# A change to a kernel

A Trainium2 kernel in raw Bass. Each change is traced through the code before it is run; then its result is given, and at the end why.

## The inputs

From the reference program:

~~~python
kernel_name = 'mk_decoder_preln_d1_seqx_r4_81d2ee'
~~~

The reference program's inputs, by name, type and shape:

~~~text
x: float32 [4, 512, 512]
ctx_2048: float32 [4, 512, 512]
L0_attn_q_w: float32 [512, 512]
L0_attn_q_b: float32 [512]
L0_attn_k_w: float32 [512, 512]
L0_attn_k_b: float32 [512]
L0_attn_v_w: float32 [512, 512]
L0_attn_v_b: float32 [512]
L0_attn_o_w: float32 [512, 512]
L0_attn_o_b: float32 [512]
L0_ffn_W_up: float32 [512, 512]
L0_ffn_W_down: float32 [512, 512]
L0_ffn_W_gate: float32 [8, 512]
L0_ffn_W_expert: float32 [512, 512]
~~~

## The kernel

This version passes the check below. Parts that the changes do not touch are left out, as marked.

~~~python
from contextlib import ExitStack
import concourse.bass as bass
from concourse import mybir
ALU = mybir.AluOpType
ACT = mybir.ActivationFunctionType
F32 = mybir.dt.float32
F32R = mybir.dt.float32r
BF16 = mybir.dt.bfloat16
B, T, D, NH = 4, 512, 512, 16
HD = D // NH
PART = 128
NT = T // PART
KC = D // PART
PAIRS = NH // 2
NE = 8
SCALE = HD ** -0.5
EPS = 1e-5
MASKED = -1.0e38
BIG = 3.0e38
RS = 3 * HD
OFF = [PART * q * (q + 1) // 2 for q in range(NT + 1)]
T_ACT, T_DVE = (0, 1, 4, 5), (2, 3, 6, 7)
QL, QH, KH, KL = range(4)
def f32(ap):
    return ap.bitcast(F32)
def wait_alone(eng, sem, value, passed):
    eng.wait_ge(sem, value)
    eng.sem_inc(passed, 1)
def need(eng, sem, value):
    if value > 0:
        eng.wait_ge(sem, value)
NPS, NGS = B * PAIRS, B * KC
NP, NG = 2 * NPS, 2 * NGS
FIRST = -4
ORDER = "s" * 14 + "cscscc" + "c" * 12
IS_SELF = [k == "s" for k in ORDER]
RANK = [ORDER[:G].count(ORDER[G]) for G in range(NG)]
SELF_AT = [G for G in range(NG) if IS_SELF[G]]
CROSS_AT = [G for G in range(NG) if not IS_SELF[G]]
SELF_END = 2 * SELF_AT[-1] + 3
WQ, WK, WV, WO = range(4)
UP, EXPERT, DOWN, HID = WV, WQ, WK, WO
GSTEPS = NT + 5
GATE_AT, UP_AT, TURN_AT, EXP_AT, DOWN_AT, UNITS = 8, 12, 13, 28, 44, 60
RING = 6
L_PV = {KC * b - 3: b for b in range(1, B)}
NS, NTB = 3, 2
FEED = tuple(PAIRS * (PAIRS * (f + B + 1) + 2) + 4 + 4 * (f // 2) for f in range(B))
def own(G):
    return 0 <= G < NG and IS_SELF[G]
def other(G):
    return 0 <= G < NG and not IS_SELF[G]
def own_rank(P):
    return 2 * RANK[P // 2] + P % 2
def feed_start(f):
    return FEED[f]
def stats_slots(j):
    z = PAIRS * PAIRS * (j - 1)
    if j <= B:
        z -= 2 * PAIRS if j == B else 0
        return [z - 8, z - 7, z, z + 1]
    if j == B + 2:
        return [z + 24, z + 25, z + 28, z + 29]
    return [z + 1, z + 5, z + 9, z + 13] if j == B + 1 else [z - 7, z - 3, z + 1, z + 5]
def norm_slots(j):
    z = PAIRS * PAIRS * (j - 1)
    if j < B:
        return [z + 16, z + 17, z + 24, z + 25]
    if j == B:
        return [z + 2, z + 3, z + 5, z + 6]
    if j == B + 2:
        return [z + 32, z + 33, z + 36, z + 37]
    return [z + 28, z + 29, z + 32, z + 33]
def f_stats_slots(f):
    z = PAIRS * (PAIRS * (f + B + 1) + 1)
    return [z + 1, z + 2, z + 4, z + 5]
def f_norm_slots(f):
    z = PAIRS * (PAIRS * (f + B + 1) + 2)
    return [z, z + 1, z + 2, z + 3]
END = (feed_start(B - 1) + UNITS) // PAIRS + 1
def plan():
    jobs = []
    def put(key, step, slot, slots, held=0):
        jobs.append((PAIRS * step + slot, slots, held, key))
    for n, G in enumerate(SELF_AT):
        put(("Q", n), 2 * G - 4, 4 if n and n % KC == 0 else 0, 4)
        put(("K", n), 2 * G - 3, 0, 4)
    for b in range(B):
        for t in range(NT):
            if b:
                put(("V", b, t), PAIRS * b - 3 + t, 4, 4)
                if t:
                    put(("L", b, t), PAIRS * b - 5, 4 + t + t // 3, 1)
            else:
                put(("V", b, t), t - 2, 4, 4)
            if b == B - 1:
                put(("O", b, t), SELF_END + min(t, 2), 4 * (t // 3), 4)
            elif b == B - 2:
                put(("O", b, t), (25, 28, 29, 29)[t], 4 * (t // 3), 4)
            else:
                put(("O", b, t), PAIRS * (b + 1) + 1 + t, 4 if t < 2 else 0, 4)
    for f in range(B):
        u = feed_start(f)
        put(("FG", f), 0, u + GATE_AT, 4, 3)
        for m in range(KC):
            if f < B - 1:
                put(("FL", f, m), 0, u + 1 + 2 * m, 1)
            put(("FU", f, m), 0, u + UP_AT + 4 * m, 4)
            put(("FE", f, m), 0, u + EXP_AT + 4 * m, 4)
            put(("FD", f, m), 0, u + DOWN_AT + 4 * m, 4)
    jobs.sort(key=lambda job: job[0])
    last, free = [None] * 2, [-10 ** 6] * 2
    bank_of, before, running, ended = {}, {}, {}, {}
    for z, slots, held, key in jobs:
        n = free.index(min(free))
        assert free[n] <= z
        bank_of[key], before[key] = n, last[n]
        last[n], free[n] = key, z + slots + held
        for part in range(slots):
            running.setdefault(z + part, []).append((key, part))
        ended.setdefault(z + slots, []).append(key)
    for b in range(1, B):
        z, key = PAIRS * (PAIRS * b - 5) + 4, ("L", b, 0)
        bank_of[key] = 2
        running.setdefault(z, []).append((key, 0))
        ended.setdefault(z + 1, []).append(key)
    for m in range(KC):
        key = ("FL", B - 1, m)
        bank_of[key] = 3 + m
        ended.setdefault(feed_start(B - 1) + 2 + m, []).append(key)
    spans = [sorted((z, z + slots + held, key) for z, slots, held, key in jobs if bank_of[key] == n) for n in range(2)]
    users = {n: [(z, end, key) for z, end, key in spans[n]] for n in range(2)}
    latest = {("t", n): None for n in range(NTB)}
    stamp = {("t", n): -10 ** 6 + n for n in range(NTB)}
    turn_bank, turn_before = {}, {}
    for P in range(NP):
        for i in range(PAIRS):
            z = PAIRS * P + i
            choice = [("t", n) for n in range(NTB)]
            for n in range(2):
                if z > PAIRS and all(end + 2 <= z or start >= z + 4 for start, end, key in users[n] if key[0] != "T"):
                    choice.append(("m", n))
            at = {c: max([start for start, end, key in users[c[1]] if start < z], default=-10 ** 6) if c[0] == "m" else stamp[c]
                  for c in choice}
            best = min(choice, key=lambda c: at[c])
            turn_bank[P, i] = best
            if best[0] == "t":
                turn_before[P, i] = latest[best]
                latest[best], stamp[best] = ("T", P, i), z
            else:
                users[best[1]].append((z, z + 1, ("T", P, i)))
    for n in range(2):
        prior = None
        for start, end, key in sorted(users[n]):
            if key[0] == "T":
                turn_before[key[1:]] = prior
            else:
                before[key] = prior
            prior = key
    return bank_of, before, running, ended, turn_bank, turn_before
BANK_OF, BEFORE, RUNNING, ENDED, TURN_BANK, TURN_BEFORE = plan()
def decoder_block(nc, dram):
    w_in = [dram[n].rearrange("(c p) n -> p c n", p=PART) for n in ("qT", "kT", "vT", "oT")]
    x_in, x2, ctx_v, out = (dram[n].rearrange("(b t p) n -> b p t n", b=B, p=PART) for n in ("x", "x2", "ctx", "out"))
    ctx_k = dram["ctxT"].rearrange("(b c p) n -> b p c n", b=B, p=PART)
    with ExitStack() as ctx:
        def sb(name, shape, dt=F32):
            return ctx.enter_context(nc.sbuf_tensor(name, shape, dt))
        def sem(name):
            return ctx.enter_context(nc.semaphore(name))
        def bank(name):
            return ctx.enter_context(nc.psum_tensor(name, [PART, T], F32))
        w_hi = sb("w_hi", [PART, 4, KC, D], F32R)
        w_lo = sb("w_lo", [PART, 4, KC, D], F32R)
        h_hi, h_lo = w_hi[:, HID], w_lo[:, HID]
        xT_hi = sb("xT_hi", [PART, KC, T], F32R)
        xT_lo = sb("xT_lo", [PART, KC, T], F32R)
        stage = sb("stage", [PART, 2, 4, T], F32R)
        stack = sb("stack", [PART, 2, 2, 2, T], F32R)
        V = [sb("V0", [PART, NT, D]), sb("V1", [PART, NT, D])]
        xln = V[0]
        probs = sb("probs", [PART, 3, OFF[NT]])
        prob = [sb(f"prob{kb}", [PART, 4, T - PART * kb]) for kb in range(NT)]
        xt = sb("xt", [PART, NT, D])
        xres = sb("xres", [PART, NT, D])
        kraw = sb("kraw", [PART, 2, T])
        cv = sb("cv", [PART, 2, NT, PART])
        cn = sb("cn", [PART, T])
        row = sb("row", [PART, T])
        o_bias, lg = row, row
        ident = sb("ident", [PART, PART])
        mask = sb("mask", [PART, T])
        neg_half = sb("neg_half", [PART, NT])
        bias = sb("bias", [PART, 3, KC])
        g_raw = sb("g_raw", [PART, KC, NE])
        g_hi = sb("g_hi", [PART, KC, PART], F32R)
        g_lo = sb("g_lo", [PART, KC, PART], F32R)
        negmax = sb("negmax", [PART, 2, 2, NT])
        rowsum = sb("rowsum", [PART, 2, 2, NT])
        rsum = sb("rsum", [PART, 2, 2, NT])
        c_rowsum = sb("c_rowsum", [PART, 3, NT, 4])
        c_rsum = sb("c_rsum", [PART, 2, NT, 4])
        stats = sb("stats", [PART, NT, 6])
        mv = sb("mv", [PART, NT, 2])
        veps = sb("veps", [PART, NT])
        rstd = sb("rstd", [PART, NT])
        f_stats = sb("f_stats", [PART, NT, 6])
        f_mv = sb("f_mv", [PART, NT, 2])
        f_veps = sb("f_veps", [PART, NT])
        f_rstd = sb("f_rstd", [PART, NT])
        logits = sb("logits", [PART, NT, NE])
        top = sb("top", [PART, NT, 8])
        gap, e2, den, rw1, rw2, rw = (sb(n, [PART, NT]) for n in ("gap", "e2", "den", "rw1", "rw2", "rw"))
        with nc.sbuf_tensor("cx", [PART, RING, 2, T], F32R) as cx:
            pass
        res2, f_xln, res1 = sb("res2", [PART, NT, D]), sb("f_xln", [PART, NT, D]), sb("res1", [PART, NT, D])
        RES = [xt, res1, res2, xres]
        raw = [probs.rearrange("p h n -> p (h n)")[:, 0:KC * D].rearrange("p (c n) -> p c n", c=KC),
               prob[0], xres, V[1]]
        f_raw = {UP: V[1], EXPERT: V[1], DOWN: V[1]}
        s_bank = [bank(f"s{i}") for i in range(NS)]
        t_bank = [bank(f"t{i}") for i in range(NTB)]
        pv_bank = bank("pv")
        m_bank = [bank("m0"), bank("m1")]
        first_bank = [*m_bank, pv_bank, t_bank[0]]
        x_loaded = [sem(f"x_loaded{t}") for t in range(NT)]
        w_loaded = [[sem(f"w_loaded{i}{c}") for c in range(KC)] for i in range(4)]
        w_hi_done = [sem(f"w_hi_done{i}") for i in range(4)]
        w_lo_done = [sem(f"w_lo_done{i}") for i in range(4)]
        wq_rest = sem("wq_rest")
        f_loaded = {UP: sem("up_loaded"), EXPERT: sem("expert_loaded"), DOWN: sem("down_loaded")}
        f_hi_done, f_lo_done = sem("f_hi_done"), sem("f_lo_done")
        small_in, made = sem("small_in"), sem("made")
        g_loaded, g_cleared, g_hi_done, g_lo_done = sem("g_loaded"), sem("g_cleared"), sem("g_hi_done"), sem("g_lo_done")
        res_loaded, res_biased = sem("res_loaded"), sem("res_biased")
        x2_stored = [sem(f"x2_stored{b}") for b in range(B - 1)]
        v_loaded, y_stored = [sem("v_loaded0"), sem("v_loaded1")], sem("y_stored")
        kraw_in = [sem("kraw_in0"), sem("kraw_in1")]
        stack_in = [[sem(f"stack_in{i}{h}") for h in range(2)] for i in range(2)]
        ln_stat, ln_mv, ln_eps, ln_rstd, ln_done = (sem(n) for n in ("ln_stat", "ln_mv", "ln_eps", "ln_rstd", "ln_done"))
        lnt_mm, lnt_hi, lnt_lo = sem("lnt_mm"), sem("lnt_hi"), sem("lnt_lo")
        q_mm, q_hi, q_lo = sem("q_mm"), sem("q_hi"), sem("q_lo")
        k_mm, k_hi, k_lo = sem("k_mm"), sem("k_hi"), sem("k_lo")
        ck_hi, ck_lo = sem("ck_hi"), sem("ck_lo")
        v_mm, v_out, o_mm, o_out = sem("v_mm"), sem("v_out"), sem("o_mm"), sem("o_out")
        s_mm, s_max, p_exp = sem("s_mm"), sem("s_max"), sem("p_exp")
        r_done, p_done = sem("r_done"), sem("p_done")
        t_mm, t_act, t_dve = sem("t_mm"), sem("t_act"), sem("t_dve")
        pv_done, cx_hi_done, cx_lo_done, cn_done = sem("pv_done"), sem("cx_hi_done"), sem("cx_lo_done"), sem("cn_done")
        cr_done, c_mm, c_mul, c_out = sem("cr_done"), sem("c_mm"), sem("c_mul"), sem("c_out")
        f_stat, f_mv_done, f_eps, f_rstd_done, f_ln = (sem(n) for n in ("f_stat", "f_mv_done", "f_eps", "f_rstd_done",
                                                                        "f_ln"))
        fl_mm, fl_hi, fl_lo = sem("fl_mm"), sem("fl_hi"), sem("fl_lo")
        gate_mm, lg_done, gate_t, gate_out, g_step, e2_done = (sem(n) for n in ("gate_mm", "lg_done", "gate_t", "gate_out",
                                                                                "g_step", "e2_done"))
        up_mm, h_hi_done, h_lo_done = sem("up_mm"), sem("h_hi_done"), sem("h_lo_done")
        exp_mm, exp_out, down_mm, y_done = sem("exp_mm"), sem("exp_out"), sem("down_mm"), sem("y_done")
        block = ctx.enter_context(nc.Block())
        def copied(P, i):
            if i in T_ACT:
                return t_act, len(T_ACT) * P + T_ACT.index(i) + 1
            return t_dve, len(T_DVE) * P + T_DVE.index(i) + 1
        def emptied(key):
            kind, n, m = key if len(key) == 3 else (*key, 0)
            if kind == "T":
                return copied(n, m)
            return {"L": (lnt_lo, KC * n + m + 1), "Q": (q_lo, SELF_AT[n] + 1 if kind == "Q" else 0), "K": (k_lo, n + 1), "V": (v_out, NT * n + m + 1),
                    "O": (o_out, NT * n + m + 1), "FL": (fl_lo, KC * n + m + 1),
                    "FG": (gate_out, n + 1), "FU": (h_lo_done, KC * n + m + 1), "FE": (exp_out, NT * n + m + 1),
                    "FD": (y_done, NT * n + m + 1)}[kind]
        def score_tile(P, i):
            return s_bank[(PAIRS * P + i) % NS][:, 0:PART * (i % NT + 1)]
        def turned_tile(P, i):
            kind, n = TURN_BANK[P, i]
            return (t_bank if kind == "t" else m_bank)[n][:, 0:T - PART * (i % NT)]
        def out_bank(key):
            return [*m_bank, pv_bank, *s_bank, *t_bank][BANK_OF[key]]
        def chunk(c):
            return slice(PART * c, PART * c + PART)
        @block.sync
        def _(sp):
            def load_x(dst, src):
                for t in range(NT):
                    sp.dma_start(dst[:, t, :], src[:, t, :]).then_inc(x_loaded[t], 16)
            def load_stack(P):
                G = P // 2
                sp.wait_ge(q_lo, G + 1)
                sp.wait_ge(k_lo if IS_SELF[G] else ck_lo, RANK[G] + 1)
                for h in range(2):
                    need(sp, s_mm, PAIRS * (P - 2) + NT * (h + 1))
                    j = 2 * (P % 2) + h
                    src = stage[HD * j:HD * j + HD, G % 2]
                    for r, pick in enumerate((slice(QH, KH + 1), slice(QH, KL + 1, 2), slice(QL, KH + 1, 2))):
                        sp.dma_start(f32(stack[HD * r:HD * r + HD, P % 2, h, :, :]), f32(src[:, pick, :]))\
                            .then_inc(stack_in[P % 2][h], 16)
            def load_kraw(G):
                n = RANK[G]
                need(sp, ck_lo, n - 1)
                sp.dma_start(kraw[:, n % 2, :], ctx_k[n // KC, :, n % KC, :]).then_inc(kraw_in[n % 2], 16)
            def load_values(G):
                n = RANK[G]
                if n >= 2:
                    sp.wait_ge(pv_done, NT * (CROSS_AT[n - 2] + 1))
                sp.dma_start(cv[:, n % 2, :, :], ctx_v[n // KC][:, :, chunk(n % KC)]).then_inc(v_loaded[n % 2], 16)
            def load_weight(name, slot):
                sp.dma_start(f_raw[slot][:, :, :], dram[name].rearrange("(c p) n -> p c n", p=PART))\
                    .then_inc(f_loaded[slot], 16)
            load_x(xt, x_in[0])
            for i in (WQ, WK):
                for c in range(KC):
                    sp.dma_start(raw[i][:, c, :], w_in[i][:, c, :]).then_inc(w_loaded[i][c], 16)
            for i, name in enumerate(("q_b", "k_b", "v_b")):
                sp.dma_start(bias[:, i, :], dram[name]).then_inc(small_in, 16)
            for i in (WV, WO):
                for c in range(KC):
                    sp.dma_start(raw[i][:, c, :], w_in[i][:, c, :]).then_inc(w_loaded[i][c], 16)
            sp.dma_start(o_bias[:, :], dram["o_b"].broadcast_to([PART, D])).then_inc(small_in, 16)
            sp.dma_start(g_raw[:, :, :], dram["gT"].rearrange("(c p) e -> p c e", p=PART)).then_inc(g_loaded, 16)
            for s in range(FIRST, END):
                if 0 <= s + 2 < NP:
                    load_stack(s + 2)
                b, p = divmod(s, PAIRS)
                if p == 4 and b + 2 < B:
                    sp.wait_ge(lnt_mm, KC * (b + 2))
                    load_x(xt, x_in[b + 2])
                if s == 1:
                    sp.wait_ge(w_lo_done[WV], KC)
                    sp.dma_start(xres[:, :, :], x_in[0]).then_inc(res_loaded, 16)
                if p == 5 + b // 3 and 1 <= b < B:
                    sp.wait_ge(o_out, NT * b)
                    sp.dma_start(x2[b - 1], xres[:, :, :]).then_inc(x2_stored[b - 1], 16)
                if p == 6 + b // 3 and 1 <= b < B:
                    sp.wait_ge(x2_stored[b - 1], 16)
                    sp.dma_start(xres[:, :, :], x_in[b]).then_inc(res_loaded, 16)
                if s == 20:
                    sp.wait_ge(lnt_mm, KC * B)
                    load_x(xt, x2[0])
                if s == 30:
                    sp.wait_ge(o_mm, NT * 3)
                    sp.wait_ge(x2_stored[1], 16)
                    load_x(res1, x2[1])
                if s % 2 == 0 and other(s // 2 + 3):
                    load_kraw(s // 2 + 3)
                if s % 2 == 1 and other((s + 1) // 2):
                    load_values((s + 1) // 2)
                if s == SELF_END:
                    sp.wait_ge(pv_done, NT * (SELF_AT[-1] + 1))
                    load_weight("upT", UP)
                if s == SELF_END + 3:
                    sp.wait_ge(f_lo_done, KC)
                    load_weight("expert", EXPERT)
                    sp.wait_ge(o_mm, NT * B)
                    sp.wait_ge(x2_stored[2], 16)
                    load_x(res2, x2[2])
                if s == SELF_END + 6:
                    sp.wait_ge(f_lo_done, 2 * KC)
                    load_weight("downT", DOWN)
                for f in range(B - 1):
                    if s == (feed_start(f) + UNITS) // PAIRS + 1:
                        sp.wait_ge(y_done, NT * (f + 1))
                        sp.dma_start(out[f], RES[f][:, :, :]).then_inc(y_stored, 16)
            for t in range(NT):
                sp.wait_ge(y_done, NT * (B - 1) + t + 1)
                sp.dma_start(out[B - 1][:, t, :], RES[B - 1][:, t, :]).then_inc(y_stored, 16)
            sp.wait_ge(y_stored, 16 * (B - 1 + NT))
        @block.tensor
        def _(pe):
            def scores(P, i):
                h, qb = divmod(i, NT)
                if qb == 0:
                    pe.wait_ge(stack_in[P % 2][h], 48 * (P // 2 + 1))
                need(pe, s_max, PAIRS * P + i - NS + 1)
                N = PART * (qb + 1)
                nc.tensor.matmul(score_tile(P, i), stack[0:RS, P % 2, h, 0, chunk(qb)],
                                 stack[0:RS, P % 2, h, 1, 0:N], start=True, stop=True).then_inc(s_mm, 1)
            def turn(P, i):
                h, kb = divmod(i, NT)
                if kb == 0:
                    if own(P // 2):
                        pe.wait_ge(p_done, PAIRS * own_rank(P) + NT * (h + 1))
                    else:
                        pe.wait_ge(p_exp, PAIRS * P + NT * (h + 1))
                if TURN_BEFORE[P, i] is not None:
                    pe.wait_ge(*emptied(TURN_BEFORE[P, i]))
                dst = turned_tile(P, i)
                for qb in range(kb, NT):
                    mm = nc.tensor.transpose(dst[:, chunk(qb - kb)],
                                             probs[:, (2 * P + h) % 3, OFF[qb] + PART * kb:OFF[qb] + PART * kb + PART],
                                             ident[:, :])
                mm.then_inc(t_mm, 1)
            def left(G):
                if IS_SELF[G]:
                    pe.wait_ge(cx_lo_done, RANK[G] + 1)
                else:
                    pe.wait_ge(c_mul, RANK[G] + 1)
            def values(G, kb):
                n = RANK[G]
                if kb == 0:
                    if G == 0:
                        pe.wait_ge(lnt_lo, KC)
                    if G in L_PV:
                        pe.wait_ge(lnt_lo, KC * L_PV[G] + 1)
                    if G > 0:
                        left(G - 1)
                    if other(G + 2):
                        pe.wait_ge(q_lo, G + 3)
                    if not IS_SELF[G]:
                        pe.wait_ge(v_loaded[n % 2], 16 * (n // 2 + 1))
                if IS_SELF[G]:
                    pe.wait_ge(v_out, NT * (n // KC) + kb + 1)
                    v = V[n // KC % 2][:, kb, chunk(n % KC)]
                else:
                    v = cv[:, n % 2, kb, :]
                pe.wait_ge(*copied(2 * G + 1, NT + kb))
                for j in range(4):
                    mm = nc.tensor.matmul(pv_bank[HD * j:HD * j + HD, PART * kb:T], v[:, HD * j:HD * j + HD],
                                          prob[kb][:, j, :], start=(kb == 0), stop=(kb == NT - 1))
                mm.then_inc(pv_done, 1)
            def three(dst, lhs, rhs, c):
                nc.tensor.matmul(dst, lhs[1], rhs[0], start=(c == 0), stop=False)
                nc.tensor.matmul(dst, lhs[0], rhs[1], start=False, stop=False)
                return nc.tensor.matmul(dst, lhs[0], rhs[0], start=False, stop=(c == KC - 1))
            def bank_for(key):
                if BANK_OF[key] == 2:
                    left(KC * key[1] - 4)
                elif BEFORE[key] is not None:
                    pe.wait_ge(*emptied(BEFORE[key]))
                else:
                    pe.wait_ge(lnt_lo, BANK_OF[key] + 1)
            def turn_x(dst, src, c):
                for t in range(NT):
                    mm = nc.tensor.transpose(dst[:, chunk(t)], src[:, t, chunk(c)], ident[:, :])
                return mm
            def fill(key, c):
                kind, n = key[0], key[1]
                m = key[2] if len(key) == 3 else 0
                dst = out_bank(key)[:, :]
                if c == 0:
                    bank_for(key)
                if kind == "L":
                    if m == 0:
                        pe.wait_ge(ln_done, NT * (n + 1))
                    turn_x(dst, xt, m).then_inc(lnt_mm, 1)
                elif kind in ("Q", "K"):
                    w = WQ if kind == "Q" else WK
                    if n == 0 and kind == "Q" and c >= 2:
                        pe.wait_ge(wq_rest, c - 1)
                    elif n == 0:
                        pe.wait_ge(w_lo_done[w], c + 1)
                    if kind == "Q" and n % KC == 0:
                        pe.wait_ge(lnt_lo, KC * (n // KC) + c + 1)
                    mm = three(dst, (w_hi[:, w, c, chunk(n % KC)], w_lo[:, w, c, chunk(n % KC)]),
                               (xT_hi[:, c, :], xT_lo[:, c, :]), c)
                    if c == KC - 1:
                        mm.then_inc(q_mm if kind == "Q" else k_mm, 1)
                elif kind == "V":
                    if n == 0 and m == 0:
                        pe.wait_ge(w_lo_done[WV], c + 1)
                    mm = three(dst, (xT_hi[:, c, chunk(m)], xT_lo[:, c, chunk(m)]), (w_hi[:, WV, c, :], w_lo[:, WV, c, :]), c)
                    if c == KC - 1:
                        mm.then_inc(v_mm, 1)
                elif kind == "O":
                    if n == 0 and m == 0:
                        pe.wait_ge(w_lo_done[WO], c + 1)
                    if m == 0:
                        pe.wait_ge(cx_lo_done, KC * n + c + 1)
                    part = cx[:, (KC * n + c) % RING]
                    mm = three(dst, (part[:, 0, chunk(m)], part[:, 1, chunk(m)]), (w_hi[:, WO, c, :], w_lo[:, WO, c, :]), c)
                    if c == KC - 1:
                        mm.then_inc(o_mm, 1)
                elif kind == "FL":
                    if m == 0:
                        pe.wait_ge(f_ln, NT * (n + 1))
                    turn_x(dst, f_xln, m).then_inc(fl_mm, 1)
                elif kind == "FG":
                    pe.wait_ge(fl_lo, KC * n + c + 1)
                    if n == 0 and c == 0:
# ... lines 478 to 502 left out
            def queries(G):
                n = RANK[G]
                left(G - 3)
                if n % KC == 0:
                    pe.wait_ge(ln_done, NT * (B + n // KC + 1))
                turn_x(pv_bank, xln, n % KC).then_inc(q_mm, 1)
            def back(G):
                pe.wait_ge(cn_done, RANK[G] + 1)
                for t in range(NT):
                    mm = nc.tensor.transpose(pv_bank[:, chunk(t)], cn[:, chunk(t)], ident[:, :])
                mm.then_inc(c_mm, 1)
            def turn_last():
                f = B - 1
                for t in range(NT):
                    pe.wait_ge(f_ln, NT * f + t + 1)
                    for m in range(KC):
                        dst = out_bank(("FL", f, m))
                        mm = nc.tensor.transpose(dst[:, chunk(t)], f_xln[:, t, chunk(m)], ident[:, :])
                        if t == NT - 1:
                            mm.then_inc(fl_mm, 1)
            def turn_gate(f):
                pe.wait_ge(lg_done, f + 1)
                dst = out_bank(("FG", f))
                for t in range(NT):
                    mm = nc.tensor.transpose(dst[:, chunk(t)], lg[:, chunk(t)], ident[:, :])
                mm.then_inc(gate_t, 1)
# ... lines 529 to 557 left out
        def _(dve):
            def top_of(P, i):
                h, qb = divmod(i, NT)
                N = PART * (qb + 1)
                dve.wait_ge(s_mm, PAIRS * P + i + 1)
                nc.vector.tensor_tensor_reduce(probs[:, (2 * P + h) % 3, OFF[qb]:OFF[qb + 1]], score_tile(P, i),
                                               mask[:, T - N:T], -SCALE, BIG, ALU.add, ALU.min,
                                               negmax[:, P % 2, h, qb:qb + 1]).then_inc(s_max, 1)
            def turned(P, i):
                h, kb = divmod(i, NT)
                dve.wait_ge(t_mm, PAIRS * P + i + 1)
                if P % 2 == 0:
                    need(dve, pv_done, NT * (P // 2 - 1) + kb + 1)
                nc.vector.tensor_copy(prob[kb][:, 2 * (P % 2) + h, :], turned_tile(P, i)).then_inc(t_dve, 1)
            def recip(P, h):
                dve.wait_ge(p_exp, PAIRS * P + NT * (h + 1))
                nc.vector.reciprocal(rsum[:, P % 2, h, :], rowsum[:, P % 2, h, :]).then_inc(r_done, 1)
            def c_recip(G):
                dve.wait_ge(p_exp, PAIRS * 2 * (G + 1))
                nc.vector.reciprocal(c_rsum[:, G % 2, :, :], c_rowsum[:, G % 3, :, :]).then_inc(cr_done, 1)
            def ln_stats(j, t):
                if j == 2 * B - 1:
                    dve.wait_ge(o_out, NT * B)
                else:
                    dve.wait_ge(x_loaded[t], 16 * (j + 1))
                src = xt if j < B else RES[j - B]
                nc.vector.bn_stats(stats[:, t, :], src[:, t, :]).then_inc(ln_stat, 1)
                dve.wait_ge(ln_stat, NT * j + t + 1)
                nc.vector.bn_aggr(mv[:, t, :], stats[:, t, :]).then_inc(ln_mv, 1)
            def f_stats_of(f, t):
                if t == 0:
                    dve.wait_ge(c_out, KC * (f + 1))
                nc.vector.bn_stats(f_stats[:, t, :], RES[f][:, t, :]).then_inc(f_stat, 1)
                dve.wait_ge(f_stat, NT * f + t + 1)
                nc.vector.bn_aggr(f_mv[:, t, :], f_stats[:, t, :]).then_inc(f_mv_done, 1)
            def split_lo(i, c):
                dve.wait_ge(w_hi_done[i], c + 1)
                nc.vector.tensor_tensor(w_lo[:, i, c, :], raw[i][:, c, :], f32(w_hi[:, i, c, :]), ALU.subtract)\
                    .then_inc(w_lo_done[i], 1)
            def ln_norm(j, t):
                if t == 0:
                    dve.wait_ge(ln_rstd, j + 1)
                    if j == B:
                        dve.wait_ge(pv_done, NT * KC * (B - 1))
                    if j > B:
                        dve.wait_ge(q_mm, CROSS_AT[KC * (j - B) - 1] + 1)
                src = xt if j < B else RES[j - B]
                dst = xt if j < B else xln
                nc.vector.tensor_scalar(dst[:, t, :], src[:, t, :], mv[:, t, 0:1], rstd[:, t:t + 1], ALU.subtract, ALU.mult)\
                    .then_inc(ln_done, 1)
            def f_norm(f, t):
                if t == 0:
                    dve.wait_ge(f_rstd_done, f + 1)
                    if f == 0:
                        dve.wait_ge(o_mm, NT * B)
                nc.vector.tensor_scalar(f_xln[:, t, :], RES[f][:, t, :], f_mv[:, t, 0:1], f_rstd[:, t:t + 1],
                                        ALU.subtract, ALU.mult).then_inc(f_ln, 1)
            def first_lo(c):
                dve.wait_ge(lnt_hi, c + 1)
                nc.vector.tensor_tensor(xT_lo[:, c, :], first_bank[c][:, :], f32(xT_hi[:, c, :]), ALU.subtract)\
                    .then_inc(lnt_lo, 1)
            def context_lo(G):
                n = RANK[G]
                dve.wait_ge(cx_hi_done, n + 1)
                part = cx[:, n % RING]
                nc.vector.scalar_tensor_tensor(out=part[:, 1, :], in0=pv_bank[:, :], scalar=bias[:, 2, n % KC:n % KC + 1],
                                               in1=f32(part[:, 0, :]), op0=ALU.add, op1=ALU.subtract).then_inc(cx_lo_done, 1)
            def empty(key):
# ... lines 626 to 632 left out
                elif kind in ("Q", "K"):
                    w, hi, lo = (WQ, QH, QL) if kind == "Q" else (WK, KH, KL)
                    G = SELF_AT[n]
# ... lines 636 to 643 left out
                elif kind == "O":
                    dve.wait_ge(res_biased, NT * n + m + 1)
                    dve.wait_ge(o_mm, NT * n + m + 1)
                    nc.vector.tensor_tensor(xres[:, m, :], src[:, :], xres[:, m, :], ALU.add).then_inc(o_out, 1)
                elif kind == "FU":
                    dve.wait_ge(h_hi_done, KC * n + m + 1)
# ... lines 650 to 663 left out
            def query_lo(G):
                dve.wait_ge(q_hi, G + 1)
                nc.vector.tensor_tensor(stage[:, G % 2, QL, :], pv_bank[:, :], f32(stage[:, G % 2, QH, :]), ALU.subtract)\
                    .then_inc(q_lo, 1)
            def back_scaled(G):
                n = RANK[G]
                dve.wait_ge(c_mm, n + 1)
                dve.wait_ge(cr_done, n + 1)
                nc.vector.tensor_tensor(cn[:, :].rearrange("p (t j d) -> p t j d", t=NT, j=4),
                                        pv_bank[:, :].rearrange("p (t j d) -> p t j d", t=NT, j=4),
                                        c_rsum[:, G % 2, :, :].unsqueeze(3).broadcast_to([PART, NT, 4, HD]),
                                        ALU.mult).then_inc(c_mul, 1)
# ... lines 676 to 712 left out
            for s in range(FIRST, END):
                b, p = divmod(s, PAIRS)
                for i in range(PAIRS):
# ... lines 716 to 727 left out
                    for key in ENDED.get(z, ()):
                        if key[0] not in ("V", "FG", "Q", "K"):
                            empty(key)
                    if s % 2 == 0 and own(s // 2 - 1) and i == 4:
# ... lines 732 to 738 left out
                    for j in range(1, 2 * B):
                        if z in stats_slots(j):
                            ln_stats(j, stats_slots(j).index(z))
                        if z in norm_slots(j):
                            ln_norm(j, norm_slots(j).index(z))
# ... lines 744 to 750 left out
        def _(act):
            def exped(P, i):
                h, qb = divmod(i, NT)
                act.wait_ge(s_max, PAIRS * P + i + 1)
                tile = probs[:, (2 * P + h) % 3, OFF[qb]:OFF[qb + 1]]
                j = 2 * (P % 2) + h
                total = rowsum[:, P % 2, h, qb:qb + 1] if own(P // 2) else c_rowsum[:, P // 2 % 3, qb, j:j + 1]
                nc.scalar.activation(tile, tile, ACT.Exp, bias=negmax[:, P % 2, h, qb:qb + 1], scale=-1.0,
                                     accum_out=total).then_inc(p_exp, 1)
            def turned(P, i):
                h, kb = divmod(i, NT)
                act.wait_ge(t_mm, PAIRS * P + i + 1)
                if P % 2 == 0 and h == 0:
                    need(act, pv_done, NT * (P // 2 - 1) + kb + 1)
                nc.scalar.activation(prob[kb][:, 2 * (P % 2) + h, :], turned_tile(P, i), ACT.Copy).then_inc(t_act, 1)
            def split_hi(i, c):
                act.wait_ge(w_loaded[i][c], 16)
                nc.scalar.activation(w_hi[:, i, c, :], raw[i][:, c, :], ACT.Copy).then_inc(w_hi_done[i], 1)
            def context_hi(G):
                n = RANK[G]
                act.wait_ge(pv_done, NT * (G + 1))
                if IS_SELF[G]:
                    if n >= RING:
                        act.wait_ge(o_mm, NT * ((n - RING) // KC + 1))
                    nc.scalar.activation(cx[:, n % RING, 0, :], pv_bank[:, :], ACT.Identity,
                                         bias=bias[:, 2, n % KC:n % KC + 1]).then_inc(cx_hi_done, 1)
                else:
                    need(act, c_out, n)
                    nc.scalar.activation(cn[:, :], pv_bank[:, :], ACT.Copy).then_inc(cn_done, 1)
            def empty(key):
# ... lines 781 to 786 left out
                elif kind in ("Q", "K"):
                    w, hi = (WQ, QH) if kind == "Q" else (WK, KH)
                    G = SELF_AT[n]
# ... lines 790 to 805 left out
                    nc.scalar.activation(lg[:, :], src, ACT.Copy).then_inc(lg_done, 1)
                elif kind == "FU":
                    act.wait_ge(up_mm, KC * n + m + 1)
                    nc.scalar.activation(h_hi[:, m, :], src, ACT.Relu).then_inc(h_hi_done, 1)
            def query_hi(G):
                act.wait_ge(q_mm, G + 1)
                act.wait_ge(stack_in[1][1], 48 * (G - 1))
                nc.scalar.activation(stage[:, G % 2, QH, :], pv_bank[:, :], ACT.Copy).then_inc(q_hi, 1)
            for c in range(KC):
                split_hi(WQ, c)
            for c in range(KC):
                split_hi(WK, c)
            for c in range(KC):
                act.wait_ge(lnt_mm, c + 1)
                nc.scalar.activation(xT_hi[:, c, :], first_bank[c][:, :], ACT.Copy).then_inc(lnt_hi, 1)
            for i in (WV, WO):
                for c in range(KC):
                    split_hi(i, c)
            act.wait_ge(small_in, 64)
            for s in range(FIRST, END):
                if s == NPS - 4:
                    act.wait_ge(g_loaded, 16)
                    act.wait_ge(g_cleared, 2)
                    nc.scalar.activation(g_hi[:, :, 0:NE], g_raw[:, :, :], ACT.Copy).then_inc(g_hi_done, 1)
                for i in range(PAIRS):
                    z = PAIRS * s + i
                    for key in ENDED.get(z, ()):
                        if key[0] not in ("O", "FE", "FD"):
                            empty(key)
                    P, k = divmod(z - 1 + PAIRS, PAIRS)
                    if other(P // 2) and own((s + 1) // 2):
                        exped(P, k)
                    if own((s + 1) // 2):
                        exped(s + 1, i)
                    if 0 <= s < NP and i in T_ACT:
                        turned(s, i)
                    if other(P // 2) and not own((s + 1) // 2):
                        exped(P, k)
                    if s % 2 == 0 and 0 <= s // 2 - 1 < NG and i == 2:
                        context_hi(s // 2 - 1)
                    if s % 2 == 1 and other((s + 3) // 2) and i == 3:
                        query_hi((s + 3) // 2)
                    for f in range(B):
                        if z == feed_start(f) + TURN_AT + 3:
                            act.wait_ge(g_step, GSTEPS * f + NT + 1)
                            nc.scalar.activation(e2[:, :], gap[:, :], ACT.Exp).then_inc(e2_done, 1)
        @block.gpsimd
        def _(pool):
            def scaled(P, h, qb):
                if qb == 0:
                    pool.wait_ge(r_done, 2 * own_rank(P) + h + 1)
                tile = probs[:, (2 * P + h) % 3, OFF[qb]:OFF[qb + 1]]
                nc.gpsimd.tensor_scalar(tile, tile, rsum[:, P % 2, h, qb:qb + 1], 0.0, ALU.mult, ALU.add).then_inc(p_done, 1)
            def ln_scale(j):
                pool.wait_ge(ln_mv, NT * (j + 1))
                nc.gpsimd.tensor_scalar(veps[:, :], mv[:, :, 1], EPS, None, ALU.add).then_inc(ln_eps, 1)
                pool.wait_ge(ln_eps, j + 1)
                nc.gpsimd.tensor_tensor(rstd[:, :], veps[:, :], neg_half[:, 0:NT], ALU.pow).then_inc(ln_rstd, 1)
            def f_scale(f):
                pool.wait_ge(f_mv_done, NT * (f + 1))
                nc.gpsimd.tensor_scalar(f_veps[:, :], f_mv[:, :, 1], EPS, None, ALU.add).then_inc(f_eps, 1)
                pool.wait_ge(f_eps, f + 1)
                nc.gpsimd.tensor_tensor(f_rstd[:, :], f_veps[:, :], neg_half[:, 0:NT], ALU.pow).then_inc(f_rstd_done, 1)
            def biased(b, t):
                if t == 0:
                    pool.wait_ge(res_loaded, 16 * (b + 1))
                nc.gpsimd.tensor_tensor(xres[:, t, :], xres[:, t, :], o_bias[:, :], ALU.add).then_inc(res_biased, 1)
            def keys(G):
                n = RANK[G]
                pool.wait_ge(kraw_in[n % 2], 16 * (n // 2 + 1))
                for i in range(2):
                    for h in range(2):
                        pool.wait_ge(stack_in[i][h], 48 * (G - 1))
                nc.gpsimd.tensor_copy(stage[:, G % 2, KH, :], kraw[:, n % 2, :]).then_inc(ck_hi, 1)
                pool.wait_ge(ck_hi, n + 1)
                nc.gpsimd.tensor_tensor(stage[:, G % 2, KL, :], kraw[:, n % 2, :], f32(stage[:, G % 2, KH, :]),
                                        ALU.subtract).then_inc(ck_lo, 1)
            def added(G):
                n = RANK[G]
                pool.wait_ge(c_mul, n + 1)
                part = RES[n // KC][:, :, chunk(n % KC)]
                nc.gpsimd.tensor_tensor(part, cn[:, :].rearrange("p (t n) -> p t n", t=NT), part, ALU.add).then_inc(c_out, 1)
            def split_lo(i, c, done):
                pool.wait_ge(w_hi_done[i], c + 1)
                nc.gpsimd.tensor_tensor(w_lo[:, i, c, :], raw[i][:, c, :], f32(w_hi[:, i, c, :]), ALU.subtract)\
                    .then_inc(done, 1)
            def f_split(n, slot, c):
                if c == 0:
                    pool.wait_ge(f_loaded[slot], 16)
                    if slot == EXPERT:
                        pool.wait_ge(q_mm, SELF_AT[-1] + 1)
                    else:
                        pool.wait_ge(v_mm if slot == UP else k_mm, NGS)
                nc.gpsimd.tensor_copy(w_hi[:, slot, c, :], f_raw[slot][:, c, :]).then_inc(f_hi_done, 1)
                pool.wait_ge(f_hi_done, KC * n + c + 1)
                nc.gpsimd.tensor_tensor(w_lo[:, slot, c, :], f_raw[slot][:, c, :], f32(w_hi[:, slot, c, :]), ALU.subtract)\
                    .then_inc(f_lo_done, 1)
            nc.gpsimd.memset(neg_half[:, :], -0.5).then_inc(made, 1)
            nc.gpsimd.memset(ident[:, :], 0.0).then_inc(made, 1)
            nc.gpsimd.memset(mask[:, :], 0.0).then_inc(made, 1)
            pool.wait_ge(made, 3)
            nc.gpsimd.affine_select(out=ident[:, :], in_=ident[:, :], compare_op=ALU.not_equal, fill=1.0, base=0,
                                    pattern=[[-1, PART]], channel_multiplier=1).then_inc(made, 1)
            square = mask[:, T - PART:T]
            nc.gpsimd.affine_select(out=square, in_=square, compare_op=ALU.is_ge, fill=MASKED, base=0,
                                    pattern=[[-1, PART]], channel_multiplier=1).then_inc(made, 1)
            ln_scale(0)
            pool.wait_ge(w_lo_done[WQ], 2)
            split_lo(WQ, 2, wq_rest)
            split_lo(WQ, 3, wq_rest)
            pool.wait_ge(w_lo_done[WK], KC)
            for i in (WV, WO):
                for c in range(KC):
                    split_lo(i, c, w_lo_done[i])
            pool.wait_ge(small_in, 64)
            for s in range(FIRST, END):
                b, p = divmod(s, PAIRS)
                if own(s // 2):
                    for qb in range(NT):
                        scaled(s, 1, qb)
                if s % 2 == 1 and other((s - 3) // 2):
                    added((s - 3) // 2)
                if s % 2 == 0 and other(s // 2 + 2):
                    keys(s // 2 + 2)
                for j in range(1, 2 * B):
                    if s == stats_slots(j)[-1] // PAIRS + (j != B + 2):
                        ln_scale(j)
                for f in range(B):
                    if s == f_stats_slots(f)[-1] // PAIRS:
                        f_scale(f)
                if 3 <= s < 3 + NT:
                    biased(0, s - 3)
                for t in range(NT):
                    if PAIRS * 2 - 1 <= s - t < NPS - 1 and (s - t) % PAIRS == 7:
                        biased((s - t) // PAIRS, t)
                    if s == NPS + t // 2:
                        biased(B - 1, t)
                if s == NPS - 8:
                    nc.gpsimd.memset(f32(g_hi[:, :, :]), 0.0).then_inc(g_cleared, 1)
                if s == NPS - 7:
                    nc.gpsimd.memset(f32(g_lo[:, :, :]), 0.0).then_inc(g_cleared, 1)
                if s == NPS:
                    pool.wait_ge(g_hi_done, 1)
                    nc.gpsimd.tensor_tensor(g_lo[:, :, 0:NE], g_raw[:, :, :], f32(g_hi[:, :, 0:NE]), ALU.subtract)\
                        .then_inc(g_lo_done, 1)
                for n, slot in enumerate((UP, EXPERT, DOWN)):
                    for c in range(KC):
                        if s == SELF_END + 1 + ((0, 1, 1, 1), (4, 4, 5, 5), (7, 7, 8, 8))[n][c]:
                            f_split(n, slot, c)
                if own((s + 1) // 2):
                    for qb in range(NT):
                        scaled(s + 1, 0, qb)
def kernel(**inputs):
    import numpy as _np
    import concourse.bacc as _bacc
    from concourse.bass_utils import run_bass_kernel_spmd as _run
    nc = _bacc.Bacc("TRN2", target_bir_lowering=False, num_devices=1, dynamic_dma_scratch_size=512)
    a = {k: _np.asarray(v) for k, v in inputs.items()}
    rows = B * T
    def column(v):
        return v.reshape(KC, PART).T
    laid = {
        "x": a["x"].reshape(rows, D),
        "ctx": a["ctx_2048"].reshape(rows, D),
        "ctxT": a["ctx_2048"].transpose(0, 2, 1).reshape(B * D, T),
        "qT": a["L0_attn_q_w"].T, "kT": a["L0_attn_k_w"].T, "vT": a["L0_attn_v_w"].T, "oT": a["L0_attn_o_w"].T,
        "q_b": column(a["L0_attn_q_b"]), "k_b": column(a["L0_attn_k_b"]),
        "v_b": column(a["L0_attn_v_b"]), "o_b": a["L0_attn_o_b"].reshape(1, D),
        "upT": a["L0_ffn_W_up"].T, "downT": a["L0_ffn_W_down"].T, "expert": a["L0_ffn_W_expert"],
        "gT": a["L0_ffn_W_gate"].T,
    }
    laid = {k: _np.ascontiguousarray(v) for k, v in laid.items()}
    dram = {k: nc.dram_tensor(f"in_{k}", list(v.shape), F32, kind="ExternalInput").ap() for k, v in laid.items()}
    dram["x2"] = nc.dram_tensor("x2", [rows, D], F32, kind="Internal").ap()
    dram["out"] = nc.dram_tensor("out", [rows, D], F32, kind="ExternalOutput").ap()
    decoder_block(nc, dram)
    r = _run(nc, [{f"in_{k}": v for k, v in laid.items()}], core_ids=[0])
    return r.results[0]["out"].reshape(B, T, D)
~~~

## The check

Each version is built for the chip and then run in the instruction-level simulator with its race detector on. The run must end, and the outputs must be finite and agree with the reference within bounds. A version can fail by a data race, a semaphore race, a deadlock, NaN or inf, wrong values, a read of memory that it has not written, or a refusal by the build. The simulator fills memory that was never written with NaN and refuses most reads of bytes that still belong to an earlier tile.

## Change 1, to the kernel above

~~~diff
--- before.py
+++ after.py
@@ -61,14 +61,14 @@
         return [z - 8, z - 7, z, z + 1]
     if j == B + 2:
         return [z + 24, z + 25, z + 28, z + 29]
-    return [z + 1, z + 5, z + 9, z + 13] if j == B + 1 else [z - 7, z - 3, z + 1, z + 5]
+    return [z + 17, z + 20, z + 24, z + 25] if j == B + 1 else [z - 7, z - 3, z + 1, z + 5]
 def norm_slots(j):
     z = PAIRS * PAIRS * (j - 1)
     if j < B:
         return [z + 16, z + 17, z + 24, z + 25]
     if j == B:
         return [z + 2, z + 3, z + 5, z + 6]
-    if j == B + 2:
+    if j <= B + 2:
         return [z + 32, z + 33, z + 36, z + 37]
     return [z + 28, z + 29, z + 32, z + 33]
 def f_stats_slots(f):
@@ -94,9 +94,9 @@
             else:
                 put(("V", b, t), t - 2, 4, 4)
             if b == B - 1:
-                put(("O", b, t), SELF_END + min(t, 2), 4 * (t // 3), 4)
+                put(("O", b, t), SELF_END + t, 0, 4)
             elif b == B - 2:
-                put(("O", b, t), (25, 28, 29, 29)[t], 4 * (t // 3), 4)
+                put(("O", b, t), (25, 28, 29, 31)[t], 4 * (t // 3), 4)
             else:
                 put(("O", b, t), PAIRS * (b + 1) + 1 + t, 4 if t < 2 else 0, 4)
     for f in range(B):
@@ -326,16 +326,18 @@
                 if s == 1:
                     sp.wait_ge(w_lo_done[WV], KC)
                     sp.dma_start(xres[:, :, :], x_in[0]).then_inc(res_loaded, 16)
-                if p == 5 + b // 3 and 1 <= b < B:
-                    sp.wait_ge(o_out, NT * b)
-                    sp.dma_start(x2[b - 1], xres[:, :, :]).then_inc(x2_stored[b - 1], 16)
-                if p == 6 + b // 3 and 1 <= b < B:
-                    sp.wait_ge(x2_stored[b - 1], 16)
-                    sp.dma_start(xres[:, :, :], x_in[b]).then_inc(res_loaded, 16)
+                for n in range(1, B):
+                    first = PAIRS * n + 5 if n < B - 1 else NPS + 1
+                    if s == first:
+                        sp.wait_ge(o_out, NT * n)
+                        sp.dma_start(x2[n - 1], xres[:, :, :]).then_inc(x2_stored[n - 1], 16)
+                    if s == first + 1:
+                        sp.wait_ge(x2_stored[n - 1], 16)
+                        sp.dma_start(xres[:, :, :], x_in[n]).then_inc(res_loaded, 16)
                 if s == 20:
                     sp.wait_ge(lnt_mm, KC * B)
                     load_x(xt, x2[0])
-                if s == 30:
+                if s == 32:
                     sp.wait_ge(o_mm, NT * 3)
                     sp.wait_ge(x2_stored[1], 16)
                     load_x(res1, x2[1])
@@ -349,6 +351,7 @@
                 if s == SELF_END + 3:
                     sp.wait_ge(f_lo_done, KC)
                     load_weight("expert", EXPERT)
+                if s == SELF_END + 4:
                     sp.wait_ge(o_mm, NT * B)
                     sp.wait_ge(x2_stored[2], 16)
                     load_x(res2, x2[2])
@@ -928,7 +931,7 @@
                 if s % 2 == 0 and other(s // 2 + 2):
                     keys(s // 2 + 2)
                 for j in range(1, 2 * B):
-                    if s == stats_slots(j)[-1] // PAIRS + (j != B + 2):
+                    if s == stats_slots(j)[-1] // PAIRS + (j not in (B + 1, B + 2)):
                         ln_scale(j)
                 for f in range(B):
                     if s == f_stats_slots(f)[-1] // PAIRS:
@@ -938,7 +941,7 @@
                 for t in range(NT):
                     if PAIRS * 2 - 1 <= s - t < NPS - 1 and (s - t) % PAIRS == 7:
                         biased((s - t) // PAIRS, t)
-                    if s == NPS + t // 2:
+                    if s == NPS + 3 + t // 2:
                         biased(B - 1, t)
                 if s == NPS - 8:
                     nc.gpsimd.memset(f32(g_hi[:, :, :]), 0.0).then_inc(g_cleared, 1)
~~~

### Trace

1. Hunks in order.
 - `stats_slots(5)`: z=256, [257,261,265,269] becomes [273,276,280,281]. `norm_slots(5)` goes from [284,285,288,289] to [288,289,292,293]. Touches stats, mv, rstd, res1, xln (V[0]).
 - `plan`: O(3,t) starts move from 296,304,312,316 to 296,304,312,320. O(2,3) moves from 236 to 252. Touches m banks, turn banks, o_mm, o_out.
 - SP: x2[2] store moves from s=30 to 33, xres reload from 31 to 34. n=1,2 stay at 13/14 and 21/22.
 - SP: res1 load moves from s=30 to 32; res2 load from 40 to 41.
 - Pool: `ln_scale(5)` moves from s=34 to 35; `biased(3,t)` from 32,32,33,33 to 35,35,36,36.

2. Constants. ORDER gives SELF_AT = 0..13, 15, 17, so SELF_END=37. CROSS_AT = 14,16,18,19,20,... FEED[0] = 8*42+4 = 340.

3. Does `assert free[n] <= z` still hold? Jobs near the moved ones: Q(15) (G=17) [240,244), K(15) [248,252), O(2,2) [232,236), O(2,3) [252,256). V(3,3) ended long before, at 200. The next jobs are O(3,0) [296,300), [304,308), [312,316), [320,324), then FL(0,0) at 341. No two of these overlap, so a bank is always free and the plan builds.

4. Bank reuse with turns. A turn takes an m bank only if `end + 2 <= z or start >= z + 4` for every non-turn job. Around O(3,3) no turn on its bank sits in 317..325. BEFORE and TURN_BEFORE are rebuilt from the new sorted users, and PE waits on `emptied(...)` for the new neighbour. O(3,3) is emptied by DVE at z=324, while a following turn starts at 326 or later. The waits point backwards in slot order.

5. cx ring reuse. `act.wait_ge(o_mm, NT * ((n - RING) // KC + 1))`: for n=14 this is 4*(8//4+1)=12, for n=15 also 12. Context for n=14 is G=15, at s=32, i=2, z=258. With the old plan o_mm reached 12 at slot 239; now O(2,3) runs c=0..3 in slots 252..255, so 12 arrives at PE slot 255. Does PE need ACT work from z≥258 to reach that point? O(2,3) needs cx_lo_done 12 (required already by O(2,0)), and a bank predecessor emptied before 252. ACT at 258 therefore waits on earlier PE work, with three slots to spare. No cycle.

6. res1 over cx. By declaration order res2, f_xln and res1 take 8 KiB each over the 24 KiB released by cx: ring slots 0-1, 2-3, 4-5. Slots 4 and 5 are last written by n=10, 11 (batch 2) and read by O(2,*). The load `wait_ge(o_mm, NT * 3)` covers those reads wherever it sits; n=12..15 use slots 0..3. At s=32 SP waits for PE slot 255, after `load_stack(34)` has been issued. That wait closes the overlay.

7. x2[2] store and reload. O(2,3) is added into xres by DVE at z=256 (s=32), raising o_out to 12. SP s=33: `wait_ge(o_out, NT * n)` with n=3 waits 12, then stores; s=34: `wait_ge(x2_stored[2], 16)`, then reloads xres and raises res_loaded to 64. Both branches run for n=1 at 13/14 and n=2 at 21/22, as before. res_loaded still gets four DMAs, each issued only after the previous batch's o_out. That o_out passed through res_biased and hence through the earlier res_loaded wait, so no two increments are in flight together.

8. biased(3,t). Pool at s=35 waits res_loaded 64, from SP s=34. Could SP at s=34 be waiting on Pool at s=35 or later? `load_stack(36)` (G=18) needs q_lo 19, ck_lo 3 and s_mm up to 8*34+8=280. `keys(18)` is at Pool s=32. query_hi(18) is at ACT s=33, and scores for pair 34 come before pair 36. None comes from Pool s=35. Its own P=35 work, `scaled(35,1,qb)`, precedes the biased lines in that iteration, and no `scaled(36,0)` exists because G=18 is cross. The DVE consumer O(3,0) is emptied at z=300 (s=37) and needs res_biased 13; O(3,2) at z=316 needs 15. Pool supplies 13, 14 at s=35 and 15, 16 at s=36.

9. o_bias shares `row` with lg. The later biased reads could meet the ACT write of lg for FG(0) (fill 348..351). PE's FG fill waits fl_lo, which an FL emptying increments at slot 342 or later. `emptied` assigns fl_lo to FL; the FL branch of `empty` is among the omitted lines, yet DVE's filter keeps FL and excludes FG. DVE has by then passed its in-order wait `res_biased` 16 for O(3,3) at 324. The chain orders lg after the last bias read.

10. Statistics for j=5. DVE at 273 waits x_loaded 16*6=96, met by the sixth load_x (x, x1, x2, x3, x2[0], res1) issued at SP s=32. Is the seventh, at s=41, able to meet an earlier wait? It waits o_mm 16; O(3,0) needs cx_lo_done 16, from context G=17 at s=36 or later, while the j=5 waits were passed by DVE at 281. Similarly the sixth follows o_mm 12, which needs cx_lo_done 12 from s=24, after the j=4 waits at 168..177.

11. ln_scale(5). `s == 281//8 + 0 = 35`. It waits ln_mv 24, set by DVE at 281 (s=35, i=1). Does DVE up to 281 need Pool beyond that point? Its turn copies need t_mm; turn(35,0) needs p_done from `scaled(35,0)`, at the tail of Pool s=34. So no. rstd is rewritten only after ln_mv 24, which follows DVE's norm 4 at 198. For mv, norm 4 had waited ln_rstd 5, so `ln_scale(4)` had already read it. For j=6, `stats_slots` at 344 come after norm 5 at 293. The condition gives s=43 for j=6 and 49 for j=7, unchanged.

12. Normalisation for j=5 at 288..293. t=0 waits ln_rstd 6 (Pool s=35) and q_mm CROSS_AT[3]+1=20; queries(19) pairs with query_hi at s=35. The old norm waited the same at 284, so this is looser. The consumer is queries(20), which waits `ln_done` 24; its copy `query_hi(20)` is at ACT s=37, i=3 (z=299). Norm ends at 293, and context_lo for G=17, which queries(20) also waits through `left(17)`, is near s=36, so the distance is adequate. If PE arrives early it only waits, since nothing DVE needs up to 293 follows queries(20). j=6 uses the same offset: norm ends at 357 with query_hi(24) at z=363.

13. res2 and f_xln. At SP s=41 `load_stack(43)` comes first, then o_mm 16 (PE slot 323, s=40) and x2_stored[2], already waited at s=34. Then j=6 stats at 344 wait x_loaded 112. f_norm(0) at 336 waits o_mm 16, which still precedes it. HID overwrites w_hi[WO] only after up_mm; the Trainium skill's TensorE page says matmuls complete in program order, so O(3,3)'s later reads of WO precede that write.

14. Weighing. The riskiest place is the later o_mm 12 against context_hi for n=14 at z=258, closed by O(2,3) finishing in slots 252..255; next comes the xres reload chain, closed by `sp.wait_ge(x2_stored[n - 1], 16)` and res_biased. Omitted lines (exact PE and DVE slot order) remain a small risk. No fault was found, so the forecast is a pass.

Verdict before the run: it passes the check (chance of passing: 90 in 100).

### Result

The version passed the check. It also gave the right result on a Trainium2 chip.

## Why change 1 passed

A near version deadlocked:

~~~text
DeadlockException: Deadlock detected!
simulate(): machine quiescent with 7 timeline(s) still parked — deadlock:
  Core 0: PE waits for SP, SP waits for DVE, DVE waits for PE.
  Core 0: PE is stuck at I-3693 (EventSemaphore, just before kernel.py:375): stack_in10 (Sem152) is 768 and must be >= 816. SP I-443 (DMACopy, kernel.py:294) would add 16, but comes 3 instructions after I-437, where SP is stuck; 47 more instructions would add to it.
  Core 0: SP is stuck at I-437 (DMACopy, kernel.py:331): o_out (Sem173) is 11 and must be >= 12. DVE I-7888 (TensorTensor, kernel.py:648) would add 1, but comes 3 instructions after I-7885, where DVE is stuck; 4 more instructions would add to it.
[cut]
~~~

From that version to this one:

~~~diff
--- before.py
+++ after.py
@@ -327,10 +327,12 @@
                     sp.wait_ge(w_lo_done[WV], KC)
                     sp.dma_start(xres[:, :, :], x_in[0]).then_inc(res_loaded, 16)
-                if p == 5 + b // 3 and 1 <= b < B:
-                    sp.wait_ge(o_out, NT * b)
-                    sp.dma_start(x2[b - 1], xres[:, :, :]).then_inc(x2_stored[b - 1], 16)
-                if p == 6 + b // 3 and 1 <= b < B:
-                    sp.wait_ge(x2_stored[b - 1], 16)
-                    sp.dma_start(xres[:, :, :], x_in[b]).then_inc(res_loaded, 16)
+                for n in range(1, B):
+                    first = PAIRS * n + 5 if n < B - 1 else NPS + 1
+                    if s == first:
+                        sp.wait_ge(o_out, NT * n)
+                        sp.dma_start(x2[n - 1], xres[:, :, :]).then_inc(x2_stored[n - 1], 16)
+                    if s == first + 1:
+                        sp.wait_ge(x2_stored[n - 1], 16)
+                        sp.dma_start(xres[:, :, :], x_in[n]).then_inc(res_loaded, 16)
                 if s == 20:
                     sp.wait_ge(lnt_mm, KC * B)
@@ -940,5 +942,5 @@
                     if PAIRS * 2 - 1 <= s - t < NPS - 1 and (s - t) % PAIRS == 7:
                         biased((s - t) // PAIRS, t)
-                    if s == NPS + t // 2:
+                    if s == NPS + 3 + t // 2:
                         biased(B - 1, t)
                 if s == NPS - 8:
~~~

The weak point was SP's queue. O(2,3) moved to slots 252–255, so DVE adds it into `xres` at z=256, in s=32, and only then does `o_out` reach 12.

The near version still stored `x2[2]` under `p == 5 + b // 3`, which for b=3 is s=30. There `sp.wait_ge(o_out, NT * b)` waits for 12 before SP can issue `load_stack(33)`, which belongs to s=31. The message fits. SP stands at I-437 with `o_out` 11. PE needs `stack_in10` at 816 = 48·17, which is P=33 in `scores`, and has 768, so the first of that load's three DMAs on this semaphore, I-443, lies behind I-437. DVE, stuck at I-7885, waits for PE and cannot reach I-7888, the add that gives 12. The exact DVE wait is not named and PE's slot loop is left out.

Here `first = PAIRS * n + 5 if n < B - 1 else NPS + 1` puts the store at s=33, after `load_stack(33)`, `load_stack(34)` and `load_stack(35)` are issued. The reload follows at s=34. In the kernel before the change O(2,3) ended at z=240, in s=30, so the s=30 store was safe. The deciding rule is from the code: a wait in an engine's stream holds back everything issued after it.

The trace in hindsight. The forecast was right. Step 7 came closest: it set `o_out` 12 at z=256 (s=32) against SP's s=33, but checked counts and branches, not whether DVE's path to 256 needs a stack loaded behind that wait. Step 6 had the missing fact for the neighbouring wait at s=32: "after `load_stack(34)` has been issued". Step 14 named the `o_mm` 12 wait as riskiest, where the near run shows the store's place in SP's stream was. Steps 9 and 12 lean on left-out lines for `empty` and the DVE slot order; the pass settles their ordering in the simulator.

To carry over. When a producer job moves later, recheck each in-order queue that waits on its result: list what that queue issues after the wait and confirm that the producer's own path does not need it, as with `load_stack` behind the `o_out` wait here.
